# Convolution, hash-bucketed attention and top-two expert feed-forward block

A Trainium2 kernel in raw Bass, and a series of changes to it. Each change is traced through the code, then its result is given.

The kernel handles 32 images in eight groups of 1024 tokens, and `pipeline` runs stages `a` to `d` for up to four different groups in one iteration on every engine. The last of these stages writes each token, with its weight and a result row number, twice into per-expert regions of `rows` in DRAM. After a schedule is built, 72 tiles of 256 rows are loaded into `xin`, and 71 of them are put through the expert weights, gated and scattered into `results` by the row number carried with each row. A final phase loads both results of every token into one of two halves of `res`, adds them and the kept `t2_all`, turns the sum on the tensor engine and stores it. All engines have their own instruction streams, and explicit semaphores such as `res_loaded`, `t3_sum`, `t3_ready` and `o_turned` order them.

## The inputs

The reference program's inputs, by name, type and shape:

~~~text
x: float32 [32, 64, 16, 16]
L0_conv_w1: float32 [576, 64]
L0_conv_b1: float32 [576]
L0_conv_w2: float32 [576, 64]
L0_conv_b2: float32 [576]
L0_conv_bias: float32 [64]
L1_attn_rotations: float32 [1, 64, 4, 4]
L1_attn_norm1_g: float32 [64]
L1_attn_norm1_b: float32 [64]
L1_attn_q_w: float32 [64, 64]
L1_attn_kv_w: float32 [64, 128]
L1_attn_norm2_g: float32 [64]
L1_attn_norm2_b: float32 [64]
L1_attn_fc1_w: float32 [64, 256]
L1_attn_fc1_b: float32 [256]
L1_attn_fc2_w: float32 [256, 64]
L1_attn_fc2_b: float32 [64]
L1_ffn_router_w: float32 [8, 64]
L1_ffn_w1: float32 [8, 682, 64]
L1_ffn_w2: float32 [8, 64, 682]
L1_ffn_w3: float32 [8, 682, 64]
~~~

## The kernel

This version passes the check below. Parts that the changes do not touch are left out, as marked.

~~~python
from contextlib import ExitStack
import concourse.bass as bass
from concourse import mybir
from concourse.bass import ds
P = 128
B, C, HH, WW = 32, 64, 16, 16
N = HH * WW
T = B * N
GB = 4
NG = B // GB
GT = GB * N
NJ = GT // P
HASHES, BUCKETS = 4, 8
M = HASHES * BUCKETS
HEADS = 8
DH = C // HEADS
DFF = 4 * C
NE = 8
HID = 682
CF = 5
CR = HID - CF * P
CH = CF + 1
MT = 256
REG = T + MT
NT = (2 * T + NE * (MT - 1)) // MT
UNROLLED = 2
NS = NT + 1
ROW = C + 2
DUMP = 2 * T
XS = 2048.0
EPS = 1e-5
TINY = 1e-30
EXP_MASK = 0x7F800000
SCALE_EXP = 127 + 13 + 127
BACK_EXP = 13 + 11
MASKED = -1e30
ALU = mybir.AluOpType
ACT = mybir.ActivationFunctionType
# ... lines 39 to 42 left out
AX = mybir.AxisListType
def hybrid_block(nc, x, conv_bias, rotations, norm1_g, norm1_b, q_w, kv_w, norm2_g, norm2_b,
                 fc1_w, fc1_b, fc2_w, fc2_b, router_w, w1, w2, w3, out):
    with ExitStack() as ctx:
        def sb(name, shape, dt=F32):
            return ctx.enter_context(nc.sbuf_tensor(name, shape, dt))
        def sem(name):
            return ctx.enter_context(nc.semaphore(name))
        rows = nc.dram_tensor("expert_rows", (NE * REG + MT, ROW), F32).ap()
        results = nc.dram_tensor("expert_results", (DUMP, C), F32).ap()
# ... lines 53 to 209 left out
        def ps(name, shape, dt=F32):
            return ctx.enter_context(nc.psum_tensor(name, shape, dt))
# ... lines 212 to 249 left out
        y_scattered = [sem(f"y_scattered{b}") for b in range(2)]
        res_loaded = [sem(f"res_loaded{b}") for b in range(2)]
        t3_ready = sem("t3_ready")
        t3_sum = sem("t3_sum")
        sched_step = sem("sched_step")
        o_turned = [sem(f"o_turned{b}") for b in range(2)]
# ... lines 256 to 343 left out
        x_rows = x.rearrange("b c h w -> (b c) (h w)")
        x_groups = x_rows.rearrange("(g s p) n -> g p s n", g=NG, s=2)
        block = ctx.enter_context(nc.Block())
        def write_pad(queue, row):
            queue.dma_start(rows[ds(row, MT), :].rearrange("(h p) w -> p h w", h=2), pad[:, :, :])\
                .then_inc(pads_written, 16)
        NSMALL = 18
        @block.sync
        def _(sp):
# ... lines 353 to 375 left out
            def iteration(a=None, b=None, c=None, d=None):
                if a is not None:
                    wait(sp, x_used, a)
                    sp.dma_start(flat, x_groups[ds(a, 1)].rearrange("g p s n -> (g p) s n")).then_inc(x_loaded, 16)
                if c is not None:
                    wait(sp, w_parts_ready, c)
                    for t, w in enumerate((w1, w3)):
                        we = w[ds(c, 1)].rearrange("e h c -> (e h) c")
                        sp.dma_start(wn[:, t, 0:CF, :], we[0:CF * P, :].rearrange("(p k) c -> p k c", k=CF))\
                            .then_inc(experts_loaded, 16)
                        sp.dma_start(wn[0:CR, t, CF, :], we[CF * P:HID, :]).then_inc(experts_loaded, 16)
                    wait(sp, w_turned, 4 * c)
                    w2e = w2[ds(c, 1)].rearrange("e c h -> (e c) h")
                    sp.dma_start(w2n[:, 0:HID], w2e).then_inc(w2_loaded, 16)
            pipeline(sp, iteration)
            sp.wait_ge(sched_ready, 1)
            write_pad(sp, NE * REG)
            for e in range(NE // 2):
                write_pad(sp, sp.value_load(pad_row[0:1, e:e + 1], min_val=0, max_val=NE * REG - MT))
            sp.wait_ge(pads_written, 16 * (NE + 1))
            sp.wait_ge(scattered, NG * 2 * NJ * 16)
            def load(t, b):
                row = sp.value_load(tile_row[0:1, ds(t, 1)], min_val=0, max_val=NE * REG)
                sp.dma_start(xin[:, b, :, :], rows[ds(row, MT), :].rearrange("(h p) w -> p h w", h=2))\
                    .then_inc(xin_loaded[b], 16)
            load(0, 0)
            load(1, 1)
            with sp.Fori(0, (NT - 1) // 2) as k:
                for b in range(2):
                    sp.wait_ge(xt_turned, 2 * k + b + 1)
                    sp.wait_ge(route_ready, 2 * k + b + 1)
                    load(2 * k + b + 2, b)
            sp.wait_ge(y_scattered[0], 32 * ((NT + 1) // 2))
            sp.wait_ge(y_scattered[1], 32 * (NT // 2))
            res_v = results.rearrange("(k i s b f p) c -> i k s p f b c", k=2, i=NG, s=2, b=2, p=P)
            def load_results(i, b):
                for k in range(2):
                    for s in range(2):
                        for f in range(2):
                            src = res_v[ds(i, 1), k, s, :, f].rearrange("i p b c -> (i p) b c")
                            sp.dma_start(res[:, b, k, 4 * s + 2 * f:4 * s + 2 * f + 2, :], src)\
                                .then_inc(res_loaded[b], 16)
            load_results(0, 0)
            load_results(1, 1)
            with sp.Fori(0, NG // 2 - 1) as k:
                for b in range(2):
                    sp.wait_ge(t3_ready, 2 * k + b + 1)
                    load_results(2 * k + b + 2, b)
        @block.gpsimd
        def _(pool):
            step = [0]
            def then(ins):
                step[0] += 1
                ins.then_inc(consts_step, 1)
                pool.wait_ge(consts_step, step[0])
            g = nc.gpsimd
            g.memset(ones[:, :], 1.0).then_inc(consts_ready, 1)
            g.memset(ident[:, :], 0.0)
            g.memset(ident16[:, :], 0.0)
            g.memset(diag_g1[:, 0:C], 0.0)
            g.memset(pair_mean[:, :], 0.5)
            g.memset(before[:, :], 1.0)
            g.memset(head_of[:, :], 1.0)
            g.memset(v_mask[:, :, :], 1.0)
            g.memset(v_heads[:, :, :], 1.0)
            g.memset(scan_keep[:, :, :], 1.0)
            g.memset(q_aug[:, :], 0.0)
            g.memset(k_aug[:, :], 0.0)
            g.memset(c_mhalf[:, :], -0.5)
            g.memset(c_64th[:, :], 1.0 / C)
            g.memset(c_eps[:, :], EPS)
            g.memset(c_group[:, :, :], float(GT))
            g.memset(xpad[:, :, :, :], 0.0)
            g.memset(hsum[:, :, :, :], 0.0)
            g.memset(n1[:, :, C:C + 1], 1.0)
            then(g.memset(picked[:, :, 0:1], 0.0))
            for m in (ident, ident16):
                g.affine_select(out=m[:, :], in_=m[:, :], compare_op=ALU.not_equal, fill=1.0, base=0,
                                pattern=[[-1, P]], channel_multiplier=1)
            pm = pair_mean[:, :].rearrange("p (a b) -> p a b", b=2)
            then(g.affine_select(out=pm, in_=pm, compare_op=ALU.is_ge, fill=0.0, base=0,
                                 pattern=[[-2, C], [0, 2]], channel_multiplier=1))
            g.affine_select(out=pm, in_=pm, compare_op=ALU.is_ge, fill=0.0, base=1,
                            pattern=[[2, C], [0, 2]], channel_multiplier=-1)
            g.affine_select(out=before[:, :], in_=before[:, :], compare_op=ALU.is_gt, fill=0.0, base=0,
                            pattern=[[1, P]], channel_multiplier=-1)
            hc = head_of[0:C, :]
            g.affine_select(out=hc, in_=hc, compare_op=ALU.is_ge, fill=0.0, base=0,
                            pattern=[[-DH, HEADS]], channel_multiplier=1)
            vm = v_mask[:, :, :].rearrange("p a (h d) -> p a h d", h=HEADS)
            g.affine_select(out=vm, in_=vm, compare_op=ALU.is_ge, fill=0.0, base=0,
                            pattern=[[P, 2], [-M, HEADS], [0, DH]], channel_multiplier=1)
            then(g.affine_select(out=v_heads[:, :, :], in_=v_heads[:, :, :], compare_op=ALU.is_ge, fill=0.0,
                                 base=0, pattern=[[P, 2], [-M, HEADS]], channel_multiplier=1))
            g.affine_select(out=hc, in_=hc, compare_op=ALU.is_ge, fill=0.0, base=DH - 1,
                            pattern=[[DH, HEADS]], channel_multiplier=-1)
            g.affine_select(out=vm, in_=vm, compare_op=ALU.is_ge, fill=0.0, base=M - 1,
                            pattern=[[-P, 2], [M, HEADS], [0, DH]], channel_multiplier=-1)
            then(g.affine_select(out=v_heads[:, :, :], in_=v_heads[:, :, :], compare_op=ALU.is_ge, fill=0.0,
                                 base=M - 1, pattern=[[-P, 2], [M, HEADS]], channel_multiplier=-1))
            for b in range(GB):
                g.tensor_copy(vblk[:, b, :, C:C + HEADS], v_heads[:, :, :])
            g.affine_select(out=scan_keep[:, :, :], in_=scan_keep[:, :, :], compare_op=ALU.not_equal, fill=0.0,
                            base=0, pattern=[[0, NE], [1, NJ + 1]], channel_multiplier=0)
            g.affine_select(out=q_aug[:, C:C + 1], in_=q_aug[:, C:C + 1], compare_op=ALU.not_equal, fill=1.0,
                            base=-C, pattern=[[0, 1]], channel_multiplier=1)
            g.affine_select(out=k_aug[:, C:C + 1], in_=k_aug[:, C:C + 1], compare_op=ALU.not_equal, fill=1.0,
                            base=-(C + 1), pattern=[[0, 1]], channel_multiplier=1)
            g.iota(descend[:, :], [[-1, BUCKETS]], base=BUCKETS, channel_multiplier=0,
                   allow_small_or_imprecise_dtypes=True)
            g.iota(region[:, :, :], [[REG // MT, NE], [0, NJ]], base=0, channel_multiplier=0,
                   allow_small_or_imprecise_dtypes=True)
            for k in range(2):
                for s in range(2):
                    for f in range(2):
                        j = 4 * s + 2 * f
                        g.iota(srow[:, k, j:j + 2, ROW - 1:ROW].rearrange("p b o -> p (b o)"), [[N, 2]],
                               base=k * T + 2 * s * N + f * P - GT, channel_multiplier=1,
                               allow_small_or_imprecise_dtypes=True)
            g.memset(wn[:, :, CF, :], 0.0)
            g.memset(w2n[:, HID:CH * P], 0.0)
            g.memset(pad[:, :, :], 0.0)
            for m, n in ((k_rows, T // MT), (g_no, NS), (e_no, NE)):
                g.iota(m[:, :], [[1, n]], base=0, channel_multiplier=0, allow_small_or_imprecise_dtypes=True)
            then(g.memset(r1[:, :], 0.0))
            g.memset(pad[:, :, ROW - 1:ROW], float(DUMP))
            g.tensor_scalar(g_row[:, :], g_no[:, :], float(MT), None, ALU.mult)
            g.tensor_scalar(k_rows[:, :], k_rows[:, :], float(MT), None, ALU.mult)
            g.tensor_scalar(region[:, :, :], region[:, :, :], float(MT), None, ALU.mult)
            pool.wait_ge(small_loaded, 16 * NSMALL)
            g.tensor_tensor(diag_g1[:, 0:C], ident[0:C, 0:C], g1[:, 0:1].broadcast_to([C, C]), ALU.mult)
            rot = proj[:, C:C + M].rearrange("c (h n) -> c h n", h=HASHES)
            g.tensor_scalar(rot[:, :, BUCKETS // 2:], rot[:, :, 0:BUCKETS // 2], -1.0, None, ALU.mult)\
                .then_inc(consts_ready, 1)
            pool.wait_ge(small_max_ready, 1)
            pool.sem_inc(waited, 1)
            g.partition_all_reduce(small_max_all[:, :], small_max[:, :], P, bass.bass_isa.ReduceOp.max)\
                .then_inc(small_max_all_ready, 1)
            def group_rstd(a):
                pool.wait_ge(gvar_ready, a + 1)
                g.tensor_tensor(grstd[:, :], gvar[:, :], c_mhalf[:, 0:2], ALU.pow).then_inc(grstd_ready, 1)
            def token_rstd(a):
                n = 0
                def step_done(ins):
                    nonlocal n
                    n += 1
                    ins.then_inc(r12_step, 1)
                    pool.wait_ge(r12_step, a * 5 + n)
# ... lines 524 to 530 left out
            def late_rstd(c, k):
                pool.wait_ge(vare_c_ready, 2 * c + k)
                g.tensor_tensor(rc[:, :], vare_c[:, :], c_mhalf[:, :], ALU.pow).then_inc(rc_ready, 1)
            def residual(b):
                pool.wait_ge(att_read, 2 * b + 2)
                wait(pool, t2_ready, b)
                g.tensor_tensor(x2t[:, :, :].rearrange("p j c -> p (j c)"),
                                u_tok[:, :, :].rearrange("p j c -> p (j c)"),
                                att[:, :, :, :].rearrange("p s j c -> p (s j c)"), ALU.add).then_inc(x2t_ready, 1)
# ... lines 540 to 547 left out
            def complete_rows(d):
                wait(pool, scattered, d * 2 * NJ * 16)
                dst = srow[:, :, :, ROW - 1]
                g.tensor_tensor(dst, dst, c_group[:, :, :], ALU.add).then_inc(dst_ready, 1)
                pool.wait_ge(wparts_ready, d + 1)
                pool.sem_inc(waited, 1)
                for k in range(2):
                    ins = g.tensor_copy(srow[:, k, :, 0:C], wparts[:, :, :].bitcast(F32))
                ins.then_inc(rows_ready, 1)
            def scatter(d, tiles_):
# ... lines 558 to 560 left out
                for j in tiles_:
                    for k in range(2):
                        g.indirect_dma_start(
                            rows[0:NE * REG, :], bass.IndirectOffsetOnAxis(ap=pos[:, k, j:j + 1], axis=0),
                            srow[:, k, j, :], None).then_inc(scattered, 16)
            def largest_weight(c):
                pool.wait_ge(w_max_ready, c + 1)
                pool.sem_inc(waited, 1)
                g.partition_all_reduce(wmax_all[:, :], wmax[:, :], P, bass.bass_isa.ReduceOp.max)\
                    .then_inc(w_max_all, 1)
# ... lines 571 to 582 left out
            def take_route(nth, b, free=None):
                pool.wait_ge(xin_loaded[b], 16 * (nth + 1))
                if free is not None:
                    pool.wait_ge(yout_ready[b], free)
                pool.sem_inc(waited, 1)
                g.tensor_copy(route[:, b, :, :], xin[:, b, :, C:C + 2]).then_inc(route_ready, 1)
            def store(nth, b):
                pool.wait_ge(yout_ready[b], nth + 1)
                pool.sem_inc(waited, 1)
                for h in range(2):
                    g.indirect_dma_start(
                        results[:, :], bass.IndirectOffsetOnAxis(ap=dest[:, b, h:h + 1], axis=0),
                        yout[:, b, h, :], None, bounds_check=DUMP - 1, oob_is_err=False)\
                        .then_inc(y_scattered[b], 16)
# ... lines 597 to 605 left out
        def _(pe):
            mm = nc.tensor.matmul
            turn = nc.tensor.transpose
            pe.wait_ge(consts_ready, 2)
            mm(bk12[0:C + 1, 0, 0:C + M + 2 * C], diag_g1[:, :], proj[:, :], start=True, stop=True)
            for a in range(2):
                mm(bk12[:, 1, a:a + 1], fc1_n[0:C, a * P:(a + 1) * P], b2c[:, :], start=True, stop=True)
            turn(bk12[:, 1, 8:8 + NE], router_n[:, :], ident[0:NE, 0:NE]).then_inc(pe_setup, 1)
            pe.wait_ge(dve_setup, DVE_SETUP)
            def pair_means(a):
                wait(pe, n1t_ready, 2 * a)
                pe.wait_ge(mean_ready, a + 1)
                mm(gmean_ps, pair_mean[:, :], mv[:, :, 0], start=True, stop=True).then_inc(gmean_ready, 1)
            def pair_variances(a):
                pe.wait_ge(chvar_ready, a + 1)
                mm(gvar_ps, pair_mean[:, :], chvar[:, :], start=True, stop=True).then_inc(gvar_done, 1)
            def convolution(a, s):
                pe.wait_ge(conv_ready, a + 1)
                if True:
                    for f in range(2):
                        o = t_ps[:, (2 * s + f) * P:(2 * s + f + 1) * P]
                        h0 = f * HH // 2
                        mm(o, xres[:, s, h0:h0 + 8, :], ident[:, :], start=True, stop=False)
                        for dy in range(3):
                            last = mm(o, hsum[:, s, h0 + dy:h0 + dy + 8, :], ident[:, :], start=False, stop=dy == 2)
# ... lines 631 to 641 left out
            def rotate(b):
                pe.wait_ge(n1t_ready, 2 * b + 2)
                wait(pe, att_read, 2 * b)
                for j in range(NJ):
                    last = mm(rot_ps[:, j * M:(j + 1) * M], n1t[:, j * P:(j + 1) * P], rot_aug[:, :],
                              start=True, stop=True)
                last.then_inc(rot_ready, 1)
            def queries(b):
                wait(pe, probt_ready, 4 * b)
                for h in range(2):
                    last = mm(bk34[0:C + 1, h, :], q_aug[:, :], n1t[:, h * 512:(h + 1) * 512], start=True, stop=True)
                last.then_inc(q_ready, 1)
            def bucket_sums(b):
# ... lines 655 to 662 left out
            def turn_pooled(b):
                pe.wait_ge(pooled_ready, b + 1)
                turn(poolt_ps, pooled[:, :], ident[:, :]).then_inc(poolt_ready, 1)
            def keys_values(b):
# ... lines 667 to 670 left out
                for m in range(GB):
                    last = mm(v_ps[:, m, :], pooled_rep[:, m, :, :].rearrange("c h m -> c (h m)"), v_aug[:, :],
                              start=True, stop=True)
                last.then_inc(kv_ready, 1)
            def scores(b, p):
# ... lines 676 to 681 left out
                for bp in range(2):
                    j, m = 2 * p + bp, 2 * (p // 2) + bp
                    last = mm(bk12[:, p % 2, bp * 256:(bp + 1) * 256], qt[:, j * P:(j + 1) * P],
                              kblk[:, m, :, :].rearrange("c h m -> c (h m)"), start=True, stop=True)
                last.then_inc(s_ready, 1)
            def turn_prob(b, p):
                pe.wait_ge(prob_ready, 4 * b + p + 1)
                wait(pe, probt_ready, 4 * b + p - 1)
                for a in range(4):
                    last = turn(bk34[:, p % 2, a * P:(a + 1) * P], prob[:, p % 2, a, :], ident[:, :])
                last.then_inc(probt_turned, 1)
# ... lines 693 to 702 left out
            def turn_n2(c):
                pe.wait_ge(n2s_ready, c + 1)
                for j in range(NJ):
                    last = turn(bk6.bitcast(F16)[:, j * P:(j + 1) * P], n2s[:, j, :], ident16[:, :])
                last.then_inc(n2_turned, 1)
# ... lines 708 to 725 left out
            def turn_wtok(c):
                pe.wait_ge(wparts_ready, c + 1)
                for j in range(NJ):
                    last = turn(bk6.bitcast(F16)[:, j * P:(j + 1) * P], wparts[:, j, :], ident16[:, :])
                last.then_inc(wt_turned, 1)
# ... lines 731 to 737 left out
            def places(d):
                pe.wait_ge(passed_ready, d + 1)
                mm(pos_ps, before[:, :], picked[:, :, 1:NJ + 1], start=True, stop=False)
                mm(pos_ps, ones[:, :], passed[:, :, 0:NJ], start=False, stop=True).then_inc(pos_counted, 1)
            def turn_weights(c, part):
                wait(pe, w_stored, 4 * c + part)
                if part == 0:
                    pe.wait_ge(w_parts_ready, c + 1)
                if part == 3:
                    pe.wait_ge(w2_loaded, 16 * c + 16)
                    pe.sem_inc(waited, 1)
                    for ch in range(CH):
                        src = w2n[:, ch:CF * P:CF] if ch < CF else w2n[:, CF * P:CH * P]
                        last = turn(bk0[:, ch * C:(ch + 1) * C], src, ident[0:C, 0:C])
                else:
                    pe.sem_inc(waited, 1)
                    for q in range(8 * part, 8 * part + 8):
# ... lines 755 to 793 left out
            pipeline(pe, iteration)
            pe.wait_ge(sums_kept, NG)
            pe.wait_ge(w_stored, 4 * NG)
            mm(bk7[:, 0:NE], ones[:, :], picked[:, :, 0], start=True, stop=True).then_inc(counted, 1)
            pe.wait_ge(sched_ready, 1)
            xt_ps = bk7[:, :].bitcast(F16)
            def turn_rows(t, b, nth):
                pe.wait_ge(xin_loaded[b], 16 * (nth + 1))
                wait(pe, xs_ready, t)
                for h in range(2):
                    last = turn(xt_ps[:, h * P:(h + 1) * P], xin[:, b, h, 0:C].bitcast(F16), ident16[:, :])
                last.then_inc(xt_turned, 1)
            def expert_of(t):
                return pe.value_load(tile_expert[0:1, ds(t, 1)], min_val=0, max_val=NE - 1)
            def up(t, b, e, between):
                pe.wait_ge(xs_ready, t + 1)
                for q in range(CH // 2):
                    m = (3 * b + q) % 2
                    for w, bank, free, ready in ((0, bk12, silu_ready, h1_ready), (1, bk34, h_ready, h3_ready)):
                        wait(pe, free, 3 * t + q - 1)
                        for ch in range(2):
                            for part in range(2):
                                last = mm(bank[:, m, ch * MT:(ch + 1) * MT],
                                          w13[:, ds(e, 1), w, 2 * q + ch, part, :].rearrange("p o n -> p (o n)"),
                                          xs[:, b, :], start=part == 0, stop=part == 1)
                        last.then_inc(ready, 1)
                    if between is not None and q > 0:
                        between(q - 1)
            def down(t, b, nth, e, h):
                if h == 0:
                    pe.wait_ge(h_ready, 3 * t + 3)
                    wait(pe, yout_ready[b], nth)
                for ch in range(CH):
                    last = mm(bk56[:, b, h * C:(h + 1) * C], hbuf[:, b, ch, h * P:(h + 1) * P],
                              w2s[:, ds(e, 1), ch, :].rearrange("p o n -> p (o n)"),
                              start=ch == 0, stop=ch == CH - 1)
                if h == 1:
                    last.then_inc(e_y_ready, 1)
            turn_rows(0, 0, 0)
            turn_rows(1, 1, 0)
            up(0, 0, expert_of(0), None)
            def two_tiles(k):
                e = [expert_of(2 * k + a) for a in range(3)]
                turn_rows(2 * k + 2, 0, k + 1)
                up(2 * k + 1, 1, e[1], lambda h: down(2 * k, 0, k, e[0], h))
                turn_rows(2 * k + 3, 1, k + 1)
                up(2 * k + 2, 0, e[2], lambda h: down(2 * k + 1, 1, k, e[1], h))
            first_then_loop(pe, (NT - 1) // 2, two_tiles, UNROLLED)
            e = expert_of(NT - 1)
            for h in range(2):
                down(NT - 1, 0, (NT - 1) // 2, e, h)
            def turn_output(k):
                for b in range(2):
                    pe.wait_ge(t3_ready, 2 * k + b + 1)
                    wait(pe, og_ready[b], k)
                    for a in range(4):
                        last = turn(bk12[:, b, a * P:(a + 1) * P], t3[:, b, 2 * a:2 * a + 2, :], ident[:, :])
                    last.then_inc(o_turned[b], 1)
            first_then_loop(pe, NG // 2, turn_output)
        @block.scalar
        def _(act):
            f = nc.scalar.activation
            act.wait_ge(consts_ready, 1)
            def store_tokens(a):
                act.wait_ge(t_ready, a + 1)
                wait(act, tok_used, a)
                f(tok[:, :, :], t_ps.rearrange("p (j c) -> p j c", j=NJ), ACT.Copy).then_inc(tok_ready, 1)
            def squares1(a):
                act.wait_ge(cent1_ready, a + 1)
                f(sq_a[:, :, :], cent_a[:, :, :], ACT.Square).then_inc(sq1_ready, 1)
            def store_n1t(a, h):
                act.wait_ge(n1_turned, 2 * a + h + 1)
                f(n1t[:, h * 512:(h + 1) * 512], bk0[0:C + 1, :], ACT.Copy).then_inc(n1t_ready, 1)
            def store_queries(b):
                act.wait_ge(q_ready, b + 1)
                f(qt[:, :], bk34[0:C + 1, :, :].rearrange("c a n -> c (a n)"), ACT.Copy).then_inc(qt_ready, 1)
            def repeat_pooled(b):
                act.wait_ge(pooledt_ready, b + 1)
                for m in range(GB):
                    ins = f(pooled_rep[:, m, :, :],
                            pooled_t[0:C + 1, M * m:M * (m + 1)].unsqueeze(1).broadcast_to([C + 1, 4, M]), ACT.Copy)
                ins.then_inc(rep_ready, 1)
            def exponentials(b, p):
                act.wait_ge(ssub_ready, 4 * b + p + 1)
                wait(act, probt_turned, 4 * b + p - 1)
                f(prob[:, p % 2, :, :].rearrange("p a n -> p (a n)"),
                  ssub[:, p % 2, :, :].rearrange("p h m -> p (h m)"), ACT.Exp, scale=DH ** -0.5)\
                    .then_inc(prob_ready, 1)
            def store_prob(b, p):
                act.wait_ge(probt_turned, 4 * b + p + 1)
                wait(act, av_ready, 4 * b + p - 1)
                f(prob_t[:, p % 2, :, :].rearrange("p a n -> p (a n)"), bk34[:, p % 2, :], ACT.Copy)\
                    .then_inc(probt_ready, 1)
            def squares2(b):
                act.wait_ge(cent2_ready, b + 1)
                f(sq_c[:, :, :], cent_c[:, :, :], ACT.Square).then_inc(sq2_ready, 1)
            def high_n2(c):
                act.wait_ge(n2_ready, c + 1)
                f(n2s[:, :, 0:C], n2[:, :, :], ACT.Copy, scale=XS).then_inc(n2hi_ready, 1)
            def store_n2t(c):
                act.wait_ge(n2_turned, c + 1)
                f(n2t, bk6.bitcast(F16), ACT.Copy).then_inc(n2t_ready, 1)
# ... lines 896 to 901 left out
            def squares3(c):
                act.wait_ge(cent3_ready, c + 1)
                f(sq_c[:, :, :], cent_c[:, :, :], ACT.Square).then_inc(sq3_ready, 1)
            def high_wtok(c):
                act.wait_ge(wtok_ready, c + 1)
                wait(act, rows_ready, c)
                f(wparts[:, :, 0:C], wtok[:, :, :], ACT.Copy, scale=XS).then_inc(whi_ready, 1)
            def store_wtok(c):
                act.wait_ge(wt_turned, c + 1)
                f(wtok_t, bk6.bitcast(F16), ACT.Copy).then_inc(wt_ready, 1)
            def router_exp(d):
                act.wait_ge(lsub_ready, d + 1)
                f(lexp[:, :, :], lsub[:, :, :], ACT.Exp, scale=small_back[:, 1:2].bitcast(F32)).then_inc(lexp_ready, 1)
# ... lines 915 to 920 left out
            def store_weights(c, part):
                act.wait_ge(w_turned, 4 * c + part + 1)
                act.sem_inc(waited, 1)
                f(w13_q[:, ds(c, 1), 8 * part:8 * part + 8, :].rearrange("p o q n -> p (o q n)"),
                  w_turn_ps, ACT.Copy).then_inc(w_stored, 1)
            def iteration(a=None, b=None, c=None, d=None):
# ... lines 927 to 957 left out
            def store_xs(t, b):
                act.wait_ge(xt_turned, t + 1)
                wait(act, h3_ready, 3 * t - 3)
                f(xs[:, b, :], bk7[:, :].bitcast(F16)[:, 0:MT], ACT.Copy).then_inc(xs_ready, 1)
            def silus(t, b):
                back = tile_back[:, ds(t, 1), 0:1].rearrange("p o n -> p (o n)")
                for q in range(CH // 2):
                    m = (3 * b + q) % 2
# ... lines 966 to 972 left out
            with act.Fori(0, (NT - 1) // 2) as k:
# ... lines 974 to 976 left out
                silus(2 * k + 2, 0)
            out_rows = out.rearrange("b c h w -> (b c) (h w)").rearrange("(g s p) n -> g p s n", g=NG, s=2)
            def store_output(k):
                for b in range(2):
# ... lines 981 to 983 left out
                    act.wait_ge(og_ready[b], k + 1)
                    act.dma_start(out_rows[ds(2 * k + b, 1)].rearrange("g p s n -> (g p) s n"),
                                  og[:, b, :].rearrange("p (s n) -> p s n", s=2)).then_inc(out_stored[b], 16)
            first_then_loop(act, NG // 2, store_output)
            for b in range(2):
                act.wait_ge(out_stored[b], 16 * (NG // 2))
        @block.vector
        def _(dve):
            v = nc.vector
            tt = v.tensor_tensor
            def wide(col, n):
                return col.unsqueeze(2).broadcast_to([col.shape[0], col.shape[1], n])
            setup = [0]
            def setup_done(ins, wait=True):
                setup[0] += 1
                ins.then_inc(dve_setup, 1)
                if wait:
                    dve.wait_ge(dve_setup, setup[0])
# ... lines 1002 to 1009 left out
            def scales(largest, exponent, scale, back, step_done):
                step_done(v.tensor_scalar(largest, largest, TINY, None, ALU.max))
                step_done(v.tensor_scalar(exponent, largest.bitcast(U32), EXP_MASK, None, ALU.bitwise_and))
                v.tensor_scalar(back, exponent, float(-BACK_EXP << 23), None, ALU.add)
                return v.tensor_scalar(scale, exponent, -1.0, float(SCALE_EXP << 23), ALU.mult, ALU.add)
# ... lines 1015 to 1027 left out
            def chained(stage, group):
                def done(ins):
                    count[stage] += 1
                    ins.then_inc(step_sem[stage], 1)
                    dve.wait_ge(step_sem[stage], group * STEPS[stage] + count[stage])
                return done
# ... lines 1034 to 1049 left out
            def pair_statistics(a):
                done = chained("a", a)
                dve.wait_ge(gvar_done, a + 1)
                v.tensor_scalar(gvar[:, :], gvar_ps, EPS, None, ALU.add).then_inc(gvar_ready, 1)
                done(v.tensor_copy(gmean[:, :], gmean_ps))
            def row_sums(a):
# ... lines 1056 to 1069 left out
                tt(hin, hin, inner[:, :, :, 2:WW + 2], ALU.add).then_inc(conv_ready, 1)
            def centre_tokens(done, src, ssum, cent, ready):
                done(v.tensor_reduce(ssum[:, :], src, AX.X, ALU.add))
                v.scalar_tensor_tensor(out=cent[:, :, :], in0=wide(ssum[:, :], C), scalar=-1.0 / C, in1=src,
                                       op0=ALU.mult, op1=ALU.add).then_inc(ready, 1)
            def centre1(a):
                dve.wait_ge(tok_ready, a + 1)
                centre_tokens(chained("a", a), tok[:, :, :], ssum_a, cent_a, cent1_ready)
# ... lines 1078 to 1083 left out
            def normalise1(a):
                dve.wait_ge(r12_ready, a + 1)
                tt(n1[:, :, 0:C], cent_a[:, :, :], wide(r12[:, :], C), ALU.mult).then_inc(n1_ready, 1)
            def normalise0(b):
                wait(dve, ut_ready, b)
                tt(u[:, :, :], cent_a[:, :, :], wide(r1[:, :], C), ALU.mult).then_inc(u_ready, 1)
# ... lines 1090 to 1107 left out
            def store_pooled(b):
                dve.wait_ge(poolt_ready, b + 1)
                v.tensor_copy(pooled_t[:, :], poolt_ps).then_inc(pooledt_ready, 1)
# ... lines 1111 to 1141 left out
            def variance_c(c, k, squares_ready):
                done = chained("c", c)
                dve.wait_ge(squares_ready, c + 1)
                done(v.tensor_reduce(ssq_c[:, :], sq_c[:, :, :], AX.X, ALU.add))
                v.tensor_scalar(vare_c[:, :], ssq_c[:, :], 1.0 / C, EPS, ALU.mult, ALU.add).then_inc(vare_c_ready, 1)
            def normalise2(c):
                dve.wait_ge(rc_ready, 2 * c + 1)
                tt(n2[:, :, :], cent_c[:, :, :], wide(rc[:, :], C), ALU.mult).then_inc(n2_ready, 1)
            def low_n2(c):
                dve.wait_ge(n2_ready, c + 1)
                dve.wait_ge(n2hi_ready, c + 1)
                v.scalar_tensor_tensor(out=n2s[:, :, C:2 * C], in0=n2[:, :, :], scalar=XS, in1=n2s[:, :, 0:C],
                                       op0=ALU.mult, op1=ALU.subtract).then_inc(n2s_ready, 1)
# ... lines 1155 to 1163 left out
            def normalise3(c):
                dve.wait_ge(rc_ready, 2 * c + 2)
                tt(wtok[:, :, :], cent_c[:, :, :], wide(rc[:, :], C), ALU.mult).then_inc(wtok_ready, 1)
            def low_wtok(c):
                dve.wait_ge(wtok_ready, c + 1)
                dve.wait_ge(whi_ready, c + 1)
                v.scalar_tensor_tensor(out=wparts[:, :, C:2 * C], in0=wtok[:, :, :], scalar=XS,
                                       in1=wparts[:, :, 0:C], op0=ALU.mult, op1=ALU.subtract).then_inc(wparts_ready, 1)
            def centre_logits(d):
                done = chained("d", d)
                dve.wait_ge(router_ready, d + 1)
                done(v.tensor_reduce(lmax[:, :], l_ps, AX.X, ALU.max))
                tt(lsub[:, :, :], l_ps, wide(lmax[:, :], NE), ALU.subtract).then_inc(lsub_ready, 1)
            def picks(d, half):
                done = chained("d", d)
                order = descend[:, :].unsqueeze(1).broadcast_to([P, NJ, NE])
                def pick(src, k):
                    done(v.tensor_reduce(pk[:, k, :], src, AX.X, ALU.max))
                    done(tt(peq[:, :, :], src, wide(pk[:, k, :], NE), ALU.is_equal))
                    done(tt(peq[:, :, :], peq[:, :, :], order, ALU.mult))
                    done(v.tensor_reduce(pfirst[:, :], peq[:, :, :], AX.X, ALU.max))
                    done(tt(oh[:, k, :, :], peq[:, :, :], wide(pfirst[:, :], NE), ALU.is_equal))
                if half == 0:
# ... lines 1187 to 1191 left out
                    done(v.scalar_tensor_tensor(out=prest[:, :, :], in0=oh[:, 0, :, :], scalar=-2.0,
                                                in1=pr[:, :, :], op0=ALU.mult, op1=ALU.add))
                    return
                pick(prest[:, :, :], 1)
                by_e = "p j e -> p e j"
# ... lines 1197 to 1205 left out
                for k in range(2):
                    tt(srow[:, k, :, C], pk[:, k, :], grec[:, :], ALU.mult)
            def row_places(d):
                done = chained("d", d)
# ... lines 1210 to 1220 left out
            def largest_weight(c):
                dve.wait_ge(experts_loaded, 64 * c + 64)
                v.tensor_reduce(wmax[:, :], wn[:, :, :, :].rearrange("p t k c -> p t (k c)"), AX.X, ALU.max,
                                apply_absolute_value=True).then_inc(w_max_ready, 1)
            def weight_scales(c):
                dve.wait_ge(w_max_all, c + 1)
                scales(wmax_all[:, :], wexp[:, :], wscale[:, :], wback[:, ds(c, 1), :].rearrange("p o t -> p (o t)"),
                       chained("w", c)).then_inc(w_scale_ready, 1)
            def low_weights(c):
# ... lines 1230 to 1237 left out
            def store_weights(c, part):
                dve.wait_ge(w_turned, 4 * c + part + 1)
                dve.sem_inc(waited, 1)
                if part == 2:
                    dst, src = w13_q[:, ds(c, 1), 16:24, :].rearrange("p o q n -> p (o q n)"), w_turn_ps
                else:
                    dst, src = w2s[:, ds(c, 1), :, :].rearrange("p o k c -> p (o k c)"), bk0[:, 0:CH * C]
                v.tensor_copy(dst, src).then_inc(w_stored, 1)
            def iteration(a=None, b=None, c=None, d=None):
                count.update(dict.fromkeys(STEPS, 0))
# ... lines 1248 to 1282 left out
                groups = dict(a=a, b=b, c=c, d=d, w=c)
                assert all(groups[k] is None or count[k] == STEPS[k] for k in STEPS), count
            pipeline(dve, iteration)
            n = 0
            def step_done(ins):
                nonlocal n
                n += 1
                ins.then_inc(sched_step, 1)
                dve.wait_ge(sched_step, n)
            dve.wait_ge(w_stored, 4 * NG)
            dve.wait_ge(counted, 1)
            step_done(v.tensor_copy(cnt8[:, :], bk7[:, 0:NE]))
# ... lines 1295 to 1319 left out
            def gated(t, b):
                back = tile_back[:, ds(t, 1), 1:2].rearrange("p o n -> p (o n)")
                for q in range(CH // 2):
                    m = (3 * b + q) % 2
                    dve.wait_ge(silu_ready, 3 * t + q + 1)
                    dve.wait_ge(h3_ready, 3 * t + q + 1)
                    v.scalar_tensor_tensor(out=hbuf[:, b, 2 * q:2 * q + 2, :].rearrange("p k n -> p (k n)"),
                                           in0=bk34[:, m, :], scalar=back, in1=silu[:, m, :],
                                           op0=ALU.mult, op1=ALU.mult).then_inc(h_ready, 1)
            def gate_out(t, b, nth):
                dve.wait_ge(e_y_ready, t + 1)
                dve.wait_ge(route_ready, t + 1)
                wait(dve, y_scattered[b], 32 * nth)
                v.tensor_copy(dest[:, b, :], route[:, b, :, 1])
                tt(yout[:, b, :, :], bk56[:, b, 0:2 * C].rearrange("p (h c) -> p h c", h=2),
                   wide(route[:, b, :, 0], C), ALU.mult).then_inc(yout_ready[b], 1)
            gated(0, 0)
            def two_tiles(k):
                gated(2 * k + 1, 1)
                gate_out(2 * k, 0, k)
                gated(2 * k + 2, 0)
                gate_out(2 * k + 1, 1, k)
            first_then_loop(dve, (NT - 1) // 2, two_tiles, UNROLLED)
            gate_out(NT - 1, 0, (NT - 1) // 2)
            def add_results(k):
                for b in range(2):
                    dve.wait_ge(res_loaded[b], 128 * (k + 1))
                    wait(dve, o_turned[b], k)
                    tt(t3[:, b, :, :], res[:, b, 0, :, :], res[:, b, 1, :, :], ALU.add).then_inc(t3_sum, 1)
                    dve.wait_ge(t3_sum, 2 * k + b + 1)
                    tt(t3[:, b, :, :].rearrange("p j c -> p (j c)"), t3[:, b, :, :].rearrange("p j c -> p (j c)"),
                       t2_all[:, ds(2 * k + b, 1), :, :].rearrange("p o j c -> p (o j c)"), ALU.add)\
                        .then_inc(t3_ready, 1)
            first_then_loop(dve, NG // 2, add_results)
DVE_SETUP = 14
STEPS = dict(a=7, b=14, c=3, d=21, w=2)
def wait(engine, semaphore, value):
    if not isinstance(value, int) or value > 0:
        engine.wait_ge(semaphore, value)
def run(group, step, *args):
    if group is not None:
        step(group, *args)
def pipeline(engine, iteration):
    iteration(a=0)
    iteration(a=1, b=0)
    iteration(a=2, b=1, c=0)
    with engine.Fori(0, NG - 3) as i:
        iteration(a=i + 3, b=i + 2, c=i + 1, d=i)
    iteration(b=NG - 1, c=NG - 2, d=NG - 3)
    iteration(c=NG - 1, d=NG - 2)
    iteration(d=NG - 1)
def first_then_loop(engine, n, body, unrolled=1):
    body(0)
    assert (n - 1) % unrolled == 0
    with engine.Fori(0, (n - 1) // unrolled) as k:
        for m in range(1, unrolled + 1):
            body(k * unrolled + m)
def kernel(**inputs):
    import numpy as np
    import concourse.bacc as bacc
    from concourse.bass_utils import run_bass_kernel_spmd
    names = ["x", "L0_conv_bias", "L1_attn_rotations", "L1_attn_norm1_g", "L1_attn_norm1_b", "L1_attn_q_w",
             "L1_attn_kv_w", "L1_attn_norm2_g", "L1_attn_norm2_b", "L1_attn_fc1_w", "L1_attn_fc1_b",
             "L1_attn_fc2_w", "L1_attn_fc2_b", "L1_ffn_router_w", "L1_ffn_w1", "L1_ffn_w2", "L1_ffn_w3"]
    nc = bacc.Bacc("TRN2", target_bir_lowering=False, num_devices=1)
    arrays, args = {}, []
    for name in names:
        a = np.ascontiguousarray(inputs[name])
        arrays[f"in_{name}"] = a
        args.append(nc.dram_tensor(f"in_{name}", a.shape, mybir.dt.from_np(a.dtype), kind="ExternalInput").ap())
    out = nc.dram_tensor("out_0", (B, C, HH, WW), F32, kind="ExternalOutput").ap()
    hybrid_block(nc, *args, out)
    r = run_bass_kernel_spmd(nc, [arrays], core_ids=[0])
    return r.results[0]["out_0"]
~~~

## The check

Each version is built for the chip and then run in the instruction-level simulator with its race detector on. The run must end, and the outputs must be finite and agree with the reference within bounds. A version can fail by a data race (a PSUM bank conflict among them), a semaphore race, a deadlock, NaN or inf, wrong values, a read of memory that it has not written, or a refusal by the build. The simulator fills memory that was never written with NaN and refuses most reads of bytes that still belong to an earlier tile.

## Change 1, to the kernel above

~~~diff
--- before.py
+++ after.py
@@ -832,12 +832,16 @@
             turn_rows(0, 0, 0)
             turn_rows(1, 1, 0)
             up(0, 0, expert_of(0), None)
-            def two_tiles(k):
-                e = [expert_of(2 * k + a) for a in range(3)]
+            def two_tiles(k, e0=None):
+                if e0 is None:
+                    e0 = expert_of(2 * k)
+                e1 = expert_of(2 * k + 1)
                 turn_rows(2 * k + 2, 0, k + 1)
-                up(2 * k + 1, 1, e[1], lambda h: down(2 * k, 0, k, e[0], h))
+                up(2 * k + 1, 1, e1, lambda h: down(2 * k, 0, k, e0, h))
+                e2 = expert_of(2 * k + 2)
                 turn_rows(2 * k + 3, 1, k + 1)
-                up(2 * k + 2, 0, e[2], lambda h: down(2 * k + 1, 1, k, e[1], h))
+                up(2 * k + 2, 0, e2, lambda h: down(2 * k + 1, 1, k, e1, h))
+                return e2
             first_then_loop(pe, (NT - 1) // 2, two_tiles, UNROLLED)
             e = expert_of(NT - 1)
             for h in range(2):
@@ -1343,7 +1347,7 @@
             gate_out(NT - 1, 0, (NT - 1) // 2)
             def add_results(k):
                 for b in range(2):
-                    dve.wait_ge(res_loaded[b], 128 * (k + 1))
+                    dve.wait_ge(res_loaded[b], 32 * (k + 1))
                     wait(dve, o_turned[b], k)
                     tt(t3[:, b, :, :], res[:, b, 0, :, :], res[:, b, 1, :, :], ALU.add).then_inc(t3_sum, 1)
                     dve.wait_ge(t3_sum, 2 * k + b + 1)
@@ -1372,8 +1376,10 @@
     body(0)
     assert (n - 1) % unrolled == 0
     with engine.Fori(0, (n - 1) // unrolled) as k:
+        carried = ()
         for m in range(1, unrolled + 1):
-            body(k * unrolled + m)
+            said = body(k * unrolled + m, *carried)
+            carried = () if said is None else (said,)
 def kernel(**inputs):
     import numpy as np
     import concourse.bacc as bacc
~~~

The change has `two_tiles` on the tensor engine return its last expert value for reuse by the next unrolled call through `first_then_loop`, and `add_results` wait for `32 * (k + 1)` on `res_loaded[b]`. Two things are to be checked: whether the value carried as `e0` is the expert of tile `2 * k`, and whether that `res_loaded[b]` count means every transfer issued by `load_results` into `res[:, b]` has landed.

`first_then_loop(pe, (NT - 1) // 2, two_tiles, UNROLLED)` makes 17 loop trips of two calls. `carried` is `()` at the first call of a trip, so that call reads `expert_of(2 * k)` itself. It returns `e2`, read at `2 * k + 2`, which is twice the next call's index. The second call's `e0` is thus the expert of its own tile `2 * k`, and `body(0)` reads its own. This place holds.

`load_results` still has three nested loops of two, so it issues eight transfers, each with `.then_inc(res_loaded[b], 16)`: 128 per group. `load_results(0, 0)` issues all eight with no wait between them. `add_results(0)` then waits for 32 on `res_loaded[0]`, the count of two transfers.

The Trainium skill's page "DMA: Bandwidth & Descriptors" says that transfers in flight on one semaphore can fill each other's count. Any two of the eight can meet this wait, including two that load the second result. The add reads all sixteen slots of `res[:, 0]`, while each transfer fills two. The wait does not determine which transfers have landed: a semaphore race on `res_loaded[0]`.

Verdict: it fails with a semaphore race.

Result: the version failed with a semaphore race.

~~~text
SemaphoreRace: DVE (I-5586) waits for semaphore $121 res_loaded0 >= 32, which can be met by SP (I-274) (incremented it to 16), SP (I-275) (incremented it to 32) and also by SP (I-278) (incremented it to 80), SP (I-279) (incremented it to 96): on hardware the wait may pass after either.
~~~

## Change 2, to the kernel above

~~~diff
--- before.py
+++ after.py
@@ -419,7 +419,7 @@
             load_results(1, 1)
             with sp.Fori(0, NG // 2 - 1) as k:
                 for b in range(2):
-                    sp.wait_ge(t3_ready, 2 * k + b + 1)
+                    sp.wait_ge(t3_sum, 2 * k + b + 1)
                     load_results(2 * k + b + 2, b)
         @block.gpsimd
         def _(pool):
~~~

The change makes the sync engine's loop wait on `t3_sum` instead of `t3_ready` before it calls `load_results` for the next group in the same half of `res`. Two things are to be checked: whether every read of `res[:, b]` is complete when `t3_sum` reaches `2 * k + b + 1`, and whether the `res_loaded[b]` wait in `add_results` counts only its own group's and earlier groups' transfers.

In `add_results`, `res` is read by one instruction: `tt(t3[:, b, :, :], res[:, b, 0, :, :], res[:, b, 1, :, :], ALU.add).then_inc(t3_sum, 1)`. The second add reads `t3` and `t2_all` only. The increment is attached to the reading add, and the Trainium skill's page "PSUM — Partial Sum Buffer" states that engine-attached updates fire on completion. Each call adds one for `b` 0 and then one for `b` 1, with a wait on `t3_sum` after each, so the value `2 * k + b + 1` belongs to the add of group `2 * k + b`. At that count both result planes of `res[:, b]` have been read, and `load_results(2 * k + b + 2, b)` may overwrite them.

A group raises `res_loaded[b]` by 8 × 16 = 128. The next group for half `b` is issued only after that add, which itself waited for `128 * (k + 1)`. While this wait stands, at most `8 * (k + 1)` transfers can have been issued on the semaphore, so the threshold is their full sum and no later transfer can contribute to it.

Verdict: it passes the check.

Result: the version passed the check.

## Change 3, to the kernel above

~~~diff
--- before.py
+++ after.py
@@ -486,12 +486,8 @@
             g.iota(region[:, :, :], [[REG // MT, NE], [0, NJ]], base=0, channel_multiplier=0,
                    allow_small_or_imprecise_dtypes=True)
             for k in range(2):
-                for s in range(2):
-                    for f in range(2):
-                        j = 4 * s + 2 * f
-                        g.iota(srow[:, k, j:j + 2, ROW - 1:ROW].rearrange("p b o -> p (b o)"), [[N, 2]],
-                               base=k * T + 2 * s * N + f * P - GT, channel_multiplier=1,
-                               allow_small_or_imprecise_dtypes=True)
+                g.iota(srow[:, k, :, ROW - 1], [[P, NJ]], base=k * T - GT, channel_multiplier=1,
+                       allow_small_or_imprecise_dtypes=True)
             g.memset(wn[:, :, CF, :], 0.0)
             g.memset(w2n[:, HID:CH * P], 0.0)
             g.memset(pad[:, :, :], 0.0)
~~~

The change fills the row-number column of `srow` with one `iota` per `k`, stepping by `P` over the `NJ` slots, in place of four. Two things are to be checked: whether the `iota` on `srow[:, k, :, ROW - 1]` writes all `NJ` slots and no other column, and whether the row number given to each slot `j` matches the order in which `load_results` reads `results` into `res`.

`srow[:, k, :, ROW - 1]` keeps the slot dimension and fixes the column, and the pattern `[[P, NJ]]` gives eight values. Two calls fill the sixteen row numbers and touch no other column. This place holds.

`complete_rows` adds `GT` once per group, so the initial `-GT` cancels at group 0. Inside a group, slot `j` on partition `p` now carries row `128 * j + p`. The number travels through `rows`, `route` and `dest`, and `store` scatters the expert output to that row of `results`.

`res_v` still splits the rows as `(k i s b f p)`, and `load_results` fills slots `4 * s + 2 * f` and the one after it with `b` 0 and 1, from offset `512 * s + 256 * b + 128 * f + p`. Slot 1 is therefore read from offset 256, where slot 2 was stored, and slot 2 from offset 128, where slot 1 was stored. Slots 5 and 6 swap likewise. Both planes swap together, and `add_results` adds them to `t2_all` slot by slot. Half of the tokens receive another token's expert output: wrong values.

Verdict: it gives wrong values.

Result: the version gave wrong values.

~~~text
output 0 (32, 64, 16, 16): relative error 8.389e-02 (under 2e-2 is asked for); farthest at (31, 42, 5, 5): -1.4443824291229248 for 1.6927058696746826
~~~

## Change 4, to the kernel above

This one passes the check and is taken as given; a later change starts from it.

~~~diff
--- before.py
+++ after.py
@@ -1372,8 +1372,10 @@
     body(0)
     assert (n - 1) % unrolled == 0
     with engine.Fori(0, (n - 1) // unrolled) as k:
+        carried = ()
         for m in range(1, unrolled + 1):
-            body(k * unrolled + m)
+            said = body(k * unrolled + m, *carried)
+            carried = () if said is None else (said,)
 def kernel(**inputs):
     import numpy as np
     import concourse.bacc as bacc
~~~

## Change 5, on top of change 4

~~~diff
--- before.py
+++ after.py
@@ -407,19 +407,16 @@
                     load(2 * k + b + 2, b)
             sp.wait_ge(y_scattered[0], 32 * ((NT + 1) // 2))
             sp.wait_ge(y_scattered[1], 32 * (NT // 2))
-            res_v = results.rearrange("(k i s b f p) c -> i k s p f b c", k=2, i=NG, s=2, b=2, p=P)
+            res_v = results.rearrange("(k i j p) c -> i k p j c", k=2, i=NG, p=P)
             def load_results(i, b):
                 for k in range(2):
-                    for s in range(2):
-                        for f in range(2):
-                            src = res_v[ds(i, 1), k, s, :, f].rearrange("i p b c -> (i p) b c")
-                            sp.dma_start(res[:, b, k, 4 * s + 2 * f:4 * s + 2 * f + 2, :], src)\
-                                .then_inc(res_loaded[b], 16)
+                    sp.dma_start(res[:, b, k, :, :], res_v[ds(i, 1), k].rearrange("i p j c -> (i p) j c"))\
+                        .then_inc(res_loaded[b], 16)
             load_results(0, 0)
             load_results(1, 1)
             with sp.Fori(0, NG // 2 - 1) as k:
                 for b in range(2):
-                    sp.wait_ge(t3_ready, 2 * k + b + 1)
+                    sp.wait_ge(t3_sum, 2 * k + b + 1)
                     load_results(2 * k + b + 2, b)
         @block.gpsimd
         def _(pool):
@@ -486,12 +483,8 @@
             g.iota(region[:, :, :], [[REG // MT, NE], [0, NJ]], base=0, channel_multiplier=0,
                    allow_small_or_imprecise_dtypes=True)
             for k in range(2):
-                for s in range(2):
-                    for f in range(2):
-                        j = 4 * s + 2 * f
-                        g.iota(srow[:, k, j:j + 2, ROW - 1:ROW].rearrange("p b o -> p (b o)"), [[N, 2]],
-                               base=k * T + 2 * s * N + f * P - GT, channel_multiplier=1,
-                               allow_small_or_imprecise_dtypes=True)
+                g.iota(srow[:, k, :, ROW - 1], [[P, NJ]], base=k * T - GT, channel_multiplier=1,
+                       allow_small_or_imprecise_dtypes=True)
             g.memset(wn[:, :, CF, :], 0.0)
             g.memset(w2n[:, HID:CH * P], 0.0)
             g.memset(pad[:, :, :], 0.0)
@@ -832,12 +825,16 @@
             turn_rows(0, 0, 0)
             turn_rows(1, 1, 0)
             up(0, 0, expert_of(0), None)
-            def two_tiles(k):
-                e = [expert_of(2 * k + a) for a in range(3)]
+            def two_tiles(k, e0=None):
+                if e0 is None:
+                    e0 = expert_of(2 * k)
+                e1 = expert_of(2 * k + 1)
                 turn_rows(2 * k + 2, 0, k + 1)
-                up(2 * k + 1, 1, e[1], lambda h: down(2 * k, 0, k, e[0], h))
+                up(2 * k + 1, 1, e1, lambda h: down(2 * k, 0, k, e0, h))
+                e2 = expert_of(2 * k + 2)
                 turn_rows(2 * k + 3, 1, k + 1)
-                up(2 * k + 2, 0, e[2], lambda h: down(2 * k + 1, 1, k, e[1], h))
+                up(2 * k + 2, 0, e2, lambda h: down(2 * k + 1, 1, k, e1, h))
+                return e2
             first_then_loop(pe, (NT - 1) // 2, two_tiles, UNROLLED)
             e = expert_of(NT - 1)
             for h in range(2):
@@ -1343,7 +1340,7 @@
             gate_out(NT - 1, 0, (NT - 1) // 2)
             def add_results(k):
                 for b in range(2):
-                    dve.wait_ge(res_loaded[b], 128 * (k + 1))
+                    dve.wait_ge(res_loaded[b], 32 * (k + 1))
                     wait(dve, o_turned[b], k)
                     tt(t3[:, b, :, :], res[:, b, 0, :, :], res[:, b, 1, :, :], ALU.add).then_inc(t3_sum, 1)
                     dve.wait_ge(t3_sum, 2 * k + b + 1)
~~~

The change numbers `srow` rows in plain slot order, loads `res` with one transfer per `k`, adjusts the `res_loaded[b]` count, waits on `t3_sum` before reloading, and carries an expert value between `two_tiles` calls. Two things are to be checked: whether the row numbers in `srow` match the order in which `res_v` reads `results`, and whether `res[:, b]` has no reader left once `t3_sum` reaches `2 * k + b + 1`.

`results` has 16384 rows, so `"(k i j p) c -> i k p j c"` with 2, 8 and 128 leaves `j` at 8. Slot `j` is read at `8192 * k + 1024 * i + 128 * j + p`. The `iota` writes `k * T - GT + 128 * j + p`, and `complete_rows` adds 1024 per group, which gives the same row for group `i`. Each output returns to the slot it left.

`load_results` now issues two transfers, one per result plane, which raise `res_loaded[b]` by 32. In the final phase the only reader of `res[:, b]` is the first add in `add_results`; it waits for `32 * (k + 1)` and increments `t3_sum` on completion. The reload waits for that add's count, `2 * k + b + 1`, so no reader is left, and no later transfer can help meet the add's wait.

On the tensor engine, the first unrolled call loads its own `e0` and returns the expert of `2 * k + 2`, which is `2 * k` for the following call. The vector engine's `two_tiles` returns nothing and still receives one argument.

Verdict: it passes the check.

Result: the version passed the check.

## Change 6, on top of change 5

~~~diff
--- before.py
+++ after.py
@@ -416,7 +416,7 @@
             load_results(1, 1)
             with sp.Fori(0, NG // 2 - 1) as k:
                 for b in range(2):
-                    sp.wait_ge(t3_sum, 2 * k + b + 1)
+                    sp.wait_ge(t3_ready, 2 * k + b + 1)
                     load_results(2 * k + b + 2, b)
         @block.gpsimd
         def _(pool):
~~~

The change makes the sync engine's loop wait on `t3_ready` instead of `t3_sum` before it calls `load_results` for the next group in the same half of `res`. Two things are to be checked: whether `t3_ready` reaching `2 * k + b + 1` implies that the add reading `res[:, b]` has completed, and whether `add_results` can raise `t3_ready` that far without the transfers this wait holds back.

`add_results` issues the add that reads `res[:, b, 0, :, :]` and `res[:, b, 1, :, :]` with `.then_inc(t3_sum, 1)`. It then executes `dve.wait_ge(t3_sum, 2 * k + b + 1)` before the second add, which alone increments `t3_ready`. Each semaphore rises once per group, in the order `b` 0, `b` 1. When `t3_ready` is `2 * k + b + 1`, the add over `res[:, b]` for that group has completed, and the reload can overwrite the half.

For groups 0 and 1 the transfers are issued by `load_results(0, 0)` and `load_results(1, 1)` ahead of the loop, so both adds of trip 0 run without the sync engine's wait. Later, the wait for `2 * k + b + 1` holds back group `2 * k + b + 2`, while that count needs only the groups up to `2 * k + b`, issued in earlier trips or ahead of the loop. `wait(dve, o_turned[b], k)` needs turns of earlier trips, and `turn_output` has no wait on `res_loaded`. The loop's three trips ask for at most 6 of the 8 increments. The sync engine's wait on `t3_ready` and the wait on `o_turned[b]` both point to an earlier group, so no circle forms.

Verdict: it passes the check.

Result: the version passed the check.
